# A change to a kernel

A Trainium2 kernel in raw Bass. Each change is traced through the code before it is run; then its result is given, and at the end why.

## The inputs

From the reference program:

~~~python
kernel_name = 'mk_seq_preln_d1_jaxref_r8_cb44a8'
~~~

The reference program's inputs, by name, type and shape:

~~~text
L0_attn_x: float32 [4, 1024, 128]
L0_attn_Wq: float32 [128, 128]
L0_attn_bq: float32 [128]
L0_attn_Wk: float32 [128, 128]
L0_attn_bk: float32 [128]
L0_attn_Wv: float32 [128, 128]
L0_attn_bv: float32 [128]
L0_attn_Wo: float32 [128, 128]
L0_attn_bo: float32 [128]
L0_attn_m: float32 [16]
L0_ffn_router_w: float32 [16, 128]
L0_ffn_gate_up_proj: float32 [16, 128, 256]
L0_ffn_down_proj: float32 [16, 128, 128]
L0_ffn_shared_gate_w: float32 [512, 128]
L0_ffn_shared_up_w: float32 [512, 128]
L0_ffn_shared_down_w: float32 [128, 512]
~~~

## The kernel

This version passes the check below. Parts that the changes do not touch are left out, as marked.

~~~python
from contextlib import ExitStack
import numpy as np
import concourse.bass as bass
from concourse import mybir
ALU = mybir.AluOpType
ACT = mybir.ActivationFunctionType
AX = mybir.AxisListType
F32 = mybir.dt.float32
F32R = mybir.dt.float32r
I32 = mybir.dt.int32
P = 128
def build_block(nc, x, Wq, bq, Wk, bk, Wv, bv, Wo, bo, m, router_w, gate_up, down, shared_gate, shared_up,
                shared_down, out):
    B, S, D = x.shape
    HEADS = m.shape[0]
    HD = D // HEADS
    E, _, F2 = gate_up.shape
    F = F2 // 2
    SF = shared_gate.shape[0]
    T = B * S
    NT = T // P
    TB = S // P
    Q = 4
    NQ = NT // Q
    QB = TB // Q
    KC = SF // P
    NG = -(-(NT + E - 1) // Q)
    SLOT_TILES = NG * Q
    SLOTS = SLOT_TILES * P
    QKV = 3 * D
    W = D + 1
    QRING = 2
    RING = 3
    EPS = 1e-5
    EC = 4
    C1 = 5
    ZERO_LOADS = 8
    ZW = SLOT_TILES * W // ZERO_LOADS
    POOL_FINAL = NQ - 2
    POOL_QUADS = 6
    assert D == P and F == P and QB == 2 and NG == 12 and KC == 4
    x_slots = nc.dram_tensor("x_slots", (SLOTS, W), F32, kind="Internal").ap()
    y_rows = nc.dram_tensor("y_rows", (1 + T + SLOTS, D), F32, kind="Internal").ap()
    x_rows = x.rearrange("b (j p) d -> p (b j) d", p=P)
    out_rows = out.rearrange("b (j p) d -> p (b j) d", p=P)
    with ExitStack() as ctx:
        def sb(name, shape, dt=F32):
            return ctx.enter_context(nc.sbuf_tensor(name, shape, dt))
        def sem(name):
            return ctx.enter_context(nc.semaphore(name))
        xres = sb("xres", [P, NT, D])
        h_rows = sb("h_rows", [P, NT, W])
# ... lines 53 to 58 left out
        mv2 = sb("mv2", [P, NT, 2])
        rs2 = sb("rs2", [P, NT])
        w_o = sb("w_o", [P, D])
        ident = sb("ident", [P, P])
        before = sb("before", [P, P])
# ... lines 64 to 73 left out
        s_act = sb("s_act", [P, 2, 512])
        s_spl = sb("s_spl", [P, 2, 2, 512], F32R)
        yT = sb("yT", [P, 512])
        top = sb("top", [P, NT])
        score = sb("score", [P, NT])
        cnt = sb("cnt", [P, E])
        tot_i = sb("tot_i", [P, E], I32)
        til_i = sb("til_i", [P, E], I32)
        til = sb("til", [P, E])
        til_end = sb("til_end", [P, E])
        base = sb("base", [P, E])
        pos_f = sb("pos_f", [P, NT])
        pos = sb("pos", [P, NT], I32)
        eid_f = sb("eid_f", [1, SLOT_TILES])
        eid = sb("eid", [1, NG + 3, 2, Q], I32)
        rank_key = sb("rank_key", [P, NT, E])
        free_row = sb("free_row", [P, SLOT_TILES])
        run_mask = sb("run_mask", [P, E, NT])
        tile_no = sb("tile_no", [1, SLOT_TILES, E])
        with ExitStack() as attention:
            def sb_a(name, shape, dt=F32):
                return attention.enter_context(nc.sbuf_tensor(name, shape, dt))
            w_raw = sb_a("w_raw", [P, 2, EC, F2])
            qkv = sb_a("qkv", [P, QRING, Q, QKV])
# ... lines 98 to 119 left out
        xg = sb("xg", [P, 2, Q, W])
        eg_act = sb("eg_act", [P, 2, Q, F])
        e_act = sb("e_act", [P, 2, Q, F])
        yg = sb("yg", [P, SLOT_TILES, D])
        home = sb("home", [P, SLOT_TILES], I32)
        away = sb("away", [P, SLOT_TILES])
        key = sb("key", [P, NT, E])
        ktop = sb("ktop", [P, NT])
        hot = sb("hot", [P, E, NT])
        run = sb("run", [P, E, NT])
        past = sb("past", [1, SLOT_TILES, E])
        bank = [ctx.enter_context(nc.psum_tensor(f"bank{i}", [P, 512], F32)) for i in range(4)]
        pair = ctx.enter_context(nc.psum_tensor("quad_banks", [P, 4, 512], F32))
        ps_xT, ps_qy, ps_vk, ps_log = bank
        ps_yT, ps_y = bank[0], bank[1]
        ps_gT, ps_aT, ps_yg = bank[3], bank[1], bank[2]
# ... lines 136 to 143 left out
        k_col, k_id, k_pool = sem("k_col"), sem("k_id"), sem("k_pool")
        z_done, zero_st = sem("z_done"), sem("zero_st")
        dch = sem("dch")
# ... lines 147 to 150 left out
        xT_mm, xT_sb = sem("xT_mm"), sem("xT_sb")
        qkv_mm, qkv_sb, sq_done, ss_done = sem("qkv_mm"), sem("qkv_sb"), sem("sq_done"), sem("ss_done")
# ... lines 153 to 155 left out
        qT_mm, qT_sb, y_mm, x1_rdy = sem("qT_mm"), sem("qT_sb"), sem("y_mm"), sem("x1_rdy")
        var2, std2, rstd2, h_rdy = sem("var2"), sem("std2"), sem("rstd2"), sem("h_rdy")
        su_mm, su_cp, su_lo, log_mm = sem("su_mm"), sem("su_cp"), sem("su_lo"), sem("log_mm")
        hT_hi_rdy, hT_rdy = sem("hT_hi_rdy"), sem("hT_rdy")
        top_rdy, score_rdy, hs_rdy, cnt_rdy, cnt_mm, pos_rdy, eid_rdy = (
            sem("top_rdy"), sem("score_rdy"), sem("hs_rdy"), sem("cnt_rdy"), sem("cnt_mm"), sem("pos_rdy"),
            sem("eid_rdy"))
        hs_pool, scat = sem("hs_pool"), sem("scat")
        s_gu_mm, s_silu, s_act_rdy, s_hi, s_spl_rdy, s_dn_mm = (
            sem("s_gu_mm"), sem("s_silu"), sem("s_act_rdy"), sem("s_hi"), sem("s_spl_rdy"), sem("s_dn_mm"))
        yT_sb, yT_mm, y_free = sem("yT_sb"), sem("yT_mm"), sem("y_free")
        xg_ld = [sem("xg_ld0"), sem("xg_ld1")]
        gT_mm, gT_sb, e_gu_mm, e_silu, e_act_rdy = (
            sem("gT_mm"), sem("gT_sb"), sem("e_gu_mm"), sem("e_silu"), sem("e_act_rdy"))
# ... lines 170 to 176 left out
        def tiles(c):
            return range(Q * c, Q * c + Q)
        STEPS = NQ + 3
        SPLIT_STEPS = (2, 4, 6, 8)
        def live(c):
            return 0 <= c < NQ
        def attended(s):
            return [c for c in range(NQ) if min(c + 3, NQ + 1) == s]
        def turned(s):
            return [c for c in range(NQ) if min(c + 4, NQ + 2) == s]
# ... lines 187 to 189 left out
        turn_no = {turn: n + 1 for n, turn in enumerate(turns)}
        def slots(dram, g):
            return dram[bass.ds(g * (Q * P), Q * P), :].rearrange("(j p) d -> p j d", p=P)
        def gate_up_banks(par):
            return pair[:, 2 * par:2 * par + 2, :].rearrange("p a (b n) -> p (a b) n", b=2)
# ... lines 195 to 209 left out
        def _(sp):
# ... lines 211 to 235 left out
            def load_group(g, par):
                sp.dma_start(xg[:, par], slots(x_slots, g)).then_inc(xg_ld[par], 16)
            def experts(i, par, stages=(3, 2, 1, 0)):
                g = i * 2 + par
                if 0 in stages:
                    if not (isinstance(i, int) and g < 2):
                        sp.wait_ge(gT_mm, g - 1)
                        sp.wait_ge(home_rdy, g - 1)
                    load_group(g, par)
# ... lines 245 to 249 left out
            for c in range(NQ):
                sp.dma_start(h_rows[:, Q * c:Q * c + Q, 0:D], y_home[:, Q * c:Q * c + Q, :]).then_inc(ld_y[c], 16)
            for c in range(NQ):
                if c < POOL_FINAL:
# ... lines 254 to 259 left out
        def _(pool):
            g = nc.gpsimd
            g.memset(eps_col[:], EPS)
            g.memset(zero_col[:], 0.0).then_inc(k_col, 1)
            g.memset(ident[:], 0.0)
            g.memset(before[:], 1.0)
            g.memset(ones[:], 1.0)
            g.memset(head_mask[:], 1.0)
            g.memset(run_mask[:], 1.0)
            g.memset(w_raw[:, 1], 0.0).then_inc(z_done, 1)
            pool.wait_ge(z_done, 1)
            g.affine_select(out=ident[:], in_=ident[:], compare_op=ALU.not_equal, fill=1.0, base=0,
                            pattern=[[-1, P]], channel_multiplier=1).then_inc(k_id, 1)
            g.affine_select(out=before[:], in_=before[:], compare_op=ALU.is_gt, fill=0.0, base=0,
                            pattern=[[1, P]], channel_multiplier=-1)
            g.affine_select(out=head_mask[:], in_=head_mask[:], compare_op=ALU.is_ge, fill=0.0, base=0,
                            pattern=[[-HD, HEADS], [0, HD]], channel_multiplier=1).then_inc(k_pool, 1)
            g.affine_select(out=run_mask[:], in_=run_mask[:], compare_op=ALU.not_equal, fill=0.0, base=0,
                            pattern=[[0, E], [1, NT]], channel_multiplier=0)
            g.iota(h_rows[:, :, D], pattern=[[P, NT]], base=1, channel_multiplier=1,
                   allow_small_or_imprecise_dtypes=True).then_inc(k_ids, 1)
            g.iota(free_row[:], pattern=[[P, SLOT_TILES]], base=1 + T, channel_multiplier=1,
                   allow_small_or_imprecise_dtypes=True).then_inc(k_ids, 1)
            g.iota(rank_key[:], pattern=[[0, NT], [-1, E]], base=E, channel_multiplier=0,
                   allow_small_or_imprecise_dtypes=True)
            g.iota(tile_no[:], pattern=[[1, SLOT_TILES], [0, E]], base=0, channel_multiplier=0,
                   allow_small_or_imprecise_dtypes=True)
            pool.wait_ge(k_pool, 1)
            g.affine_select(out=head_mask[:], in_=head_mask[:], compare_op=ALU.is_ge, fill=0.0, base=HD - 1,
                            pattern=[[HD, HEADS], [0, HD]], channel_multiplier=-1).then_inc(k_pool, 1)
            def scale_heads(c, col, r_col, done):
                pool.wait_ge(rn_rdy, c + 1)
                v = qkv[:, c % QRING, :, col:col + D].rearrange("p j (n d) -> p j n d", d=HD)
                r = rn[:, c % 2, :, r_col:r_col + HEADS].unsqueeze(3).broadcast_to([P, Q, HEADS, HD])
                g.tensor_tensor(v, v, r, ALU.mult).then_inc(done, 1)
            def add_bo(c):
                if c == 0:
                    pool.wait_ge(ld_wo, 16 * 2)
                pool.wait_ge(var1, c + 1)
                pool.wait_ge(xT_mm, turn_no["x", c])
                r = xres[:, Q * c:Q * c + Q, :]
                g.tensor_tensor(r, r, b_o[:].unsqueeze(1).broadcast_to([P, Q, D]), ALU.add).then_inc(bo_add, 1)
            def hT_lo(c):
                pool.wait_ge(hT_hi_rdy, c + 1)
                g.tensor_tensor(hT[:, 1, 512 * c:512 * c + 512], hT_raw[:, c % 2],
                                hT[:, 0, 512 * c:512 * c + 512].bitcast(F32), ALU.subtract).then_inc(hT_rdy, 1)
            def split_lo(n):
                e = slice(n * EC, n * EC + EC)
                pool.wait_ge(we_hi, n + 1)
                g.tensor_tensor(w_gu[:, 1, e, :], w_raw[:, n % 2], w_gu[:, 0, e, :].bitcast(F32), ALU.subtract
                                ).then_inc(we_lo, 1)
            for s in range(STEPS):
                if live(s - 1):
                    scale_heads(s - 1, 2 * D, HEADS, v_rdy)
                    scale_heads(s - 1, 0, 0, q_rdy)
                for c in turned(s):
                    hT_lo(c)
                if live(s - 1):
                    add_bo(s - 1)
                if s in SPLIT_STEPS:
                    split_lo(SPLIT_STEPS.index(s))
            pool.wait_ge(score_rdy, 1)
            pool.wait_ge(xT_mm, 2 * NQ)
            for c in range(POOL_QUADS):
                t = slice(Q * c, Q * c + Q)
                g.tensor_tensor(h_rows[:, t, 0:D], h_rows[:, t, 0:D], score[:, t].unsqueeze(2).broadcast_to([P, Q, D]), ALU.mult
                                ).then_inc(hs_pool, 1)
            pool.wait_ge(zero_st, 16 * ZERO_LOADS)
            pool.wait_ge(pos_rdy, 1)
            pool.wait_ge(k_ids, 2)
            for t in range(NT):
                if t < Q * POOL_QUADS:
                    pool.wait_ge(hs_pool, t // Q + 1)
                else:
                    pool.wait_ge(hs_rdy, t - Q * POOL_QUADS + 1)
                g.indirect_dma_start(out=x_slots, out_offset=bass.IndirectOffsetOnAxis(ap=pos[:, t:t + 1], axis=0),
                                     in_=h_rows[:, t, :], in_offset=None).then_inc(scat, 16)
            for g_no in range(NG):
                pool.wait_ge(home_rdy, g_no + 1)
                pool.wait_ge(yg_rdy, g_no + 1)
                for n in range(Q * g_no, Q * g_no + Q):
                    g.indirect_dma_start(out=y_rows, out_offset=bass.IndirectOffsetOnAxis(ap=home[:, n:n + 1], axis=0),
                                         in_=yg[:, n, :], in_offset=None).then_inc(back, 16)
            for c in range(POOL_FINAL):
                pool.wait_ge(ld_y[c], 16)
                pool.wait_ge(y_free, c + 2)
                r = xres[:, Q * c:Q * c + Q, :]
                g.tensor_tensor(r, r, h_rows[:, Q * c:Q * c + Q, 0:D], ALU.add).then_inc(fin_pool, 1)
        @block.scalar
        def _(act):
            a = nc.scalar
            act.dma_start(m_col[:], m.unsqueeze(1).broadcast_to([HEADS, HD])).then_inc(ld_m, 16)
            for dst, src in ((w_qkv[:, 0:D], Wq), (w_qkv[:, D:2 * D], Wk), (w_qkv[:, 2 * D:QKV], Wv)):
                act.dma_start(dst, src).then_inc(ld_wa, 16)
            act.wait_ge(xT_mm, turn_no["x", 0])
            a.copy(xT[:, 0], ps_xT[:]).then_inc(xT_sb, 1)
            act.wait_ge(ld_m, 16)
# ... lines 357 to 359 left out
            a.activation(m_tmp[:, 3:4], m_tmp[:, 2:3], ACT.Exp, bias=zero_col[:],
                         scale=-float(np.log(S))).then_inc(ach, 1)
            def std(dst, mv, var, done, c):
                t = slice(Q * c, Q * c + Q)
                act.wait_ge(var, c + 1)
                a.activation(dst[:, t], mv[:, t, 1], ACT.Sqrt, bias=eps_col[:], scale=1.0).then_inc(done, 1)
            def norm_h(c):
                act.wait_ge(rstd2, c + 1)
                for t in tiles(c):
                    last = a.activation(h_rows[:, t, 0:D], xres[:, t, :], ACT.Identity, bias=nm2[:, t:t + 1],
                                        scale=rs2[:, t:t + 1])
                last.then_inc(h_rdy, 1)
            def xT_copy(c):
                act.wait_ge(xT_mm, turn_no["x", c])
                if c >= 2:
                    act.wait_ge(qkv_mm, 2 * (c - 1))
                a.copy(xT[:, c % 2], ps_xT[:]).then_inc(xT_sb, 1)
            def hT_hi(c):
                act.wait_ge(xT_mm, turn_no["h", c])
                if c >= 2:
                    act.wait_ge(hT_rdy, c - 1)
                a.copy(hT_raw[:, c % 2], ps_xT[:]).then_inc(xT_sb, 1)
                act.wait_ge(xT_sb, turn_no["h", c])
                a.copy(hT[:, 0, 512 * c:512 * c + 512], hT_raw[:, c % 2]).then_inc(hT_hi_rdy, 1)
            def square(c):
                act.wait_ge(qkv_sb, 2 * (c + 1))
                if c >= 1:
                    act.wait_ge(ss_done, c)
                a.activation(sq[:], qkv[:, c % QRING, :, 0:2 * D], ACT.Square).then_inc(sq_done, 1)
            def head_norms(c):
                act.wait_ge(ssum, c + 1)
                if c >= 2:
                    act.wait_ge(q_rdy, c - 1)
                a.activation(rn[:, c % 2], ss[:, c % 2], ACT.Sqrt).then_inc(nrm, 1)
            def qT_copy(c):
                act.wait_ge(qT_mm, c + 1)
                if c >= RING:
                    act.wait_ge(y_mm, c - RING + 1)
                a.copy(qT[:, c % RING], ps_qy[:]).then_inc(qT_sb, 1)
            def wb_copy(b):
                act.wait_ge(wb_mm, b + 1)
                if b >= 2:
                    act.wait_ge(y_mm, QB * (b - 1))
                a.copy(wb[:, b % 2], ps_vk[:, D:2 * D]).then_inc(wb_rdy, 1)
            def split_hi(n):
                act.wait_ge(ld_we[n], 16)
                a.copy(w_gu[:, 0, n * EC:n * EC + EC, :], w_raw[:, n % 2]).then_inc(we_hi, 1)
            def weights_hi(n):
                act.wait_ge(su_mm, n + 1)
                dst = (sgT, suT, sdT, rwT)[n][:, 0]
                a.copy(dst, setup_bank[:, 0:dst.shape[1]]).then_inc(su_cp, 1)
            def silu_shared(c, k):
                n = c * KC + k
                act.wait_ge(s_gu_mm, n + 1)
                a.activation(sg_act[:, k % 2], pair[:, 2 * (k % 2)], ACT.Silu).then_inc(s_silu, 1)
            def hi_shared(c, k):
                act.wait_ge(s_act_rdy, c * KC + k + 1)
                if not (isinstance(c, int) and c == 0 and k < 2):
                    act.wait_ge(s_dn_mm, c * KC + k - 1)
                a.copy(s_spl[:, k % 2, 0], s_act[:, k % 2]).then_inc(s_hi, 1)
# ... lines 420 to 423 left out
            for s in range(STEPS):
# ... lines 425 to 432 left out
                if 1 <= s < 5:
                    weights_hi(s - 1)
                if live(s):
                    square(s)
                if live(s - 1):
                    qT_copy(s - 1)
                for c in attended(s):
                    std(rs2, mv2, var2, std2, c)
                if s >= 1 and live(s + 1):
                    xT_copy(s + 1)
                if live(s):
                    head_norms(s)
                for c in attended(s):
                    norm_h(c)
                if live(s - 1) and (s - 1) % 2:
                    wb_copy((s - 1) // 2)
            silu_shared(0, 1)
            hi_shared(0, 0)
            silu_shared(0, 2)
            hi_shared(0, 1)
            act.wait_ge(top_rdy, 1)
            a.activation(score[:], top[:], ACT.Sigmoid).then_inc(score_rdy, 1)
            act.wait_ge(score_rdy, 1)
            act.wait_ge(xT_mm, 2 * NQ)
            for t in range(Q * POOL_QUADS, NT):
                a.activation(h_rows[:, t, 0:D], h_rows[:, t, 0:D], ACT.Copy, scale=score[:, t:t + 1]).then_inc(hs_rdy, 1)
            silu_shared(0, 3)
            hi_shared(0, 2)
            def yT_copy(c):
                act.wait_ge(s_dn_mm, (c + 1) * KC)
                a.copy(yT[:], ps_yT[:]).then_inc(yT_sb, 1)
# ... lines 464 to 499 left out
        def _(dve):
            v = nc.vector
            links = [0]
            def link(ins):
                links[0] += 1
                ins.then_inc(dch, 1)
                dve.wait_ge(dch, links[0])
            def stats(c, st, mv, done):
                for t in tiles(c):
                    last = v.bn_stats(st[:, t, :], xres[:, t, :])
                link(last)
                for t in tiles(c):
                    last = v.bn_aggr(mv[:, t, :], st[:, t, :])
                last.then_inc(done, 1)
            def x_stats(c):
                dve.wait_ge(ld_x[c], 16)
                stats(c, st1, mv1, var1)
            def x_scales(c):
                t = slice(Q * c, Q * c + Q)
                dve.wait_ge(std1, c + 1)
                v.reciprocal(rs1[:, t], rs1[:, t]).then_inc(rstd1, 1)
            def h_scales(c):
                t = slice(Q * c, Q * c + Q)
                dve.wait_ge(std2, c + 1)
                link(v.reciprocal(rs2[:, t], rs2[:, t]))
                v.scalar_tensor_tensor(out=nm2[:, t], in0=mv2[:, t, 0], scalar=-1.0, in1=rs2[:, t], op0=ALU.mult,
                                       op1=ALU.mult).then_inc(rstd2, 1)
            def take_qkv(c):
                if c == 0:
# ... lines 529 to 533 left out
                for j, t in enumerate(tiles(c)):
# ... lines 535 to 538 left out
                    if j % 2:
                        last.then_inc(qkv_sb, 1)
            def head_sums(c):
                dve.wait_ge(sq_done, c + 1)
                if c >= 2:
                    dve.wait_ge(nrm, c - 1)
                v.tensor_reduce(ss[:, c % 2], sq[:].rearrange("p j (n d) -> p j n d", d=HD), AX.X, ALU.add
                                ).then_inc(ss_done, 1)
                dve.wait_ge(ss_done, c + 1)
                v.tensor_scalar(ss[:, c % 2], ss[:, c % 2], 1e-24, None, ALU.max).then_inc(ssum, 1)
            def inv_norms(c):
                dve.wait_ge(nrm, c + 1)
                v.reciprocal(rn[:, c % 2], rn[:, c % 2]).then_inc(rn_rdy, 1)
            def mask_vk(b):
                dve.wait_ge(vk_mm, QB * (b + 1))
                if b >= 2:
                    dve.wait_ge(wb_mm, b - 1)
                v.tensor_tensor(vkm[:, b % 2], ps_vk[:, 0:D], head_mask[:], ALU.mult).then_inc(vkm_rdy, 1)
            def add_attn(c):
                dve.wait_ge(y_mm, c + 1)
                dve.wait_ge(bo_add, c + 1)
                r = xres[:, Q * c:Q * c + Q, :]
                v.tensor_tensor(r, ps_qy[:].rearrange("p (j d) -> p j d", d=D), r, ALU.add).then_inc(x1_rdy, 1)
                dve.wait_ge(x1_rdy, c + 1)
                stats(c, st2, mv2, var2)
            def weights_lo(n):
                dve.wait_ge(su_cp, n + 1)
                w = (sgT, suT, sdT, rwT)[n]
                v.tensor_tensor(w[:, 1], setup_bank[:, 0:w.shape[2]], w[:, 0].bitcast(F32), ALU.subtract
                                ).then_inc(su_lo, 1)
            def act_shared(c, k):
                dve.wait_ge(s_silu, c * KC + k + 1)
                if not (isinstance(c, int) and c == 0 and k < 2):
                    dve.wait_ge(s_spl_rdy, c * KC + k - 1)
                v.tensor_tensor(s_act[:, k % 2], pair[:, 2 * (k % 2) + 1], sg_act[:, k % 2], ALU.mult
                                ).then_inc(s_act_rdy, 1)
            def lo_shared(c, k):
                dve.wait_ge(s_hi, c * KC + k + 1)
                v.tensor_tensor(s_spl[:, k % 2, 1], s_act[:, k % 2], s_spl[:, k % 2, 0].bitcast(F32), ALU.subtract
                                ).then_inc(s_spl_rdy, 1)
            dve.wait_ge(k_id, 1)
            v.tensor_scalar(center[:], ident[:], -1.0 / D, None, ALU.add).then_inc(center_rdy, 1)
            x_stats(0)
            dve.wait_ge(ach, 1)
# ... lines 583 to 586 left out
            for s in range(STEPS):
                if live(s):
                    take_qkv(s)
                if s == 0:
                    dve.wait_ge(ach, 2)
                    dve.wait_ge(k_pool, 2)
                    link(v.tensor_scalar(head_mask[:], head_mask[:], m_tmp[:, 3:4], None, ALU.mult))
                for c in attended(s):
                    add_attn(c)
                if live(s - 1) and (s - 1) % 2:
                    mask_vk((s - 1) // 2)
                if 1 <= s < 5:
                    weights_lo(s - 1)
                if live(s):
                    head_sums(s)
                if live(s + 1):
                    x_scales(s + 1)
                for c in attended(s):
                    h_scales(c)
                if live(s + 2):
                    x_stats(s + 2)
                if live(s):
                    inv_norms(s)
            v.engine_nop().then_inc(y_free, 1)
            act_shared(0, 0)
            act_shared(0, 1)
            lo_shared(0, 0)
            dve.wait_ge(log_mm, NQ)
            dve.wait_ge(k_pool, 2)
            logits = ps_log[:].rearrange("p (t e) -> p t e", e=E)
            v.tensor_reduce(top[:], logits, AX.X, ALU.max).then_inc(top_rdy, 1)
            dve.wait_ge(top_rdy, 1)
            link(v.tensor_tensor(key[:], logits, top[:].unsqueeze(2).broadcast_to([P, NT, E]), ALU.is_equal))
            link(v.tensor_tensor(key[:], key[:], rank_key[:], ALU.mult))
            link(v.tensor_reduce(ktop[:], key[:], AX.X, ALU.max))
            link(v.tensor_tensor(hot[:].rearrange("p e t -> p t e"), key[:],
                                 ktop[:].unsqueeze(2).broadcast_to([P, NT, E]), ALU.is_equal))
            v.tensor_reduce(cnt[:], hot[:], AX.X, ALU.add).then_inc(cnt_rdy, 1)
            link(v.tensor_tensor_scan(run[:].rearrange("p e t -> p (e t)"), run_mask[:].rearrange("p e t -> p (e t)"),
                                      hot[:].rearrange("p e t -> p (e t)"), 0.0, ALU.mult, ALU.add))
            act_shared(0, 2)
            lo_shared(0, 1)
            dve.wait_ge(cnt_mm, 1)
            link(v.tensor_scalar(tot_i[:], ps_vk[:, 32:32 + E], float(P - 1), None, ALU.add))
            link(v.tensor_scalar(til_i[:], tot_i[:], P.bit_length() - 1, None, ALU.logical_shift_right))
            link(v.tensor_copy(til[:], til_i[:]))
            link(v.tensor_tensor_scan(til_end[:], ones[:, 0:E], til[:], 0.0, ALU.mult, ALU.add))
            link(v.tensor_tensor(base[:], til_end[:], til[:], ALU.subtract))
            link(v.tensor_scalar(base[:], base[:], float(P), -1.0, ALU.mult, ALU.add))
            link(v.tensor_tensor(base[:], ps_vk[:, 0:E], base[:], ALU.add))
            link(v.tensor_tensor(run[:], run[:], base[:].unsqueeze(2).broadcast_to([P, E, NT]), ALU.add))
            link(v.tensor_tensor(run[:], run[:], hot[:], ALU.mult))
            link(v.tensor_reduce(pos_f[:], run[:].rearrange("p e t -> p t e"), AX.X, ALU.add))
            v.tensor_copy(pos[:], pos_f[:]).then_inc(pos_rdy, 1)
            act_shared(0, 3)
            lo_shared(0, 2)
            link(v.tensor_tensor(past[:], til_end[0:1, :].unsqueeze(1).broadcast_to([1, SLOT_TILES, E]), tile_no[:],
                                 ALU.is_le))
            link(v.tensor_reduce(eid_f[:], past[:], AX.X, ALU.add))
            v.tensor_scalar(eid[:, 3:NG + 3, 0], eid_f[:].rearrange("o (g j) -> o g j", j=Q), float(E - 1), float(D), ALU.min,
                            ALU.mult).then_inc(eid_rdy, 1)
            v.tensor_scalar(eid[:, 1:NG + 1, 1], eid_f[:].rearrange("o (g j) -> o g j", j=Q), float(E - 1), float(D), ALU.min,
                            ALU.mult).then_inc(eid_rdy, 1)
            def add_shared(c):
                dve.wait_ge(yT_mm, c + 1)
                r = xres[:, bass.ds(c * Q, Q), :]
                v.tensor_tensor(r, ps_y[:].rearrange("p (j d) -> p j d", d=D), r, ALU.add).then_inc(y_free, 1)
            def shared(lo, hi):
                if lo > 0:
# ... lines 656 to 674 left out
            def experts(i, par, stages=(3, 2, 1, 0)):
                g = i * 2 + par
                if 0 in stages:
                    dve.wait_ge(xg_ld[par], (i + 1) * 16)
                    here = bass.ds(g * Q, Q)
                    v.scalar_tensor_tensor(out=away[:, here], in0=xg[:, par, :, D], scalar=0.0, in1=free_row[:, here],
                                           op0=ALU.is_equal, op1=ALU.mult).then_inc(away_rdy, 1)
                    dve.wait_ge(away_rdy, g + 1)
                    v.tensor_tensor(home[:, here], xg[:, par, :, D], away[:, here], ALU.add).then_inc(home_rdy, 1)
                    dve.wait_ge(gT_hi, g + 1)
                    v.tensor_tensor(xgT[:, par, 1], ps_gT[:], xgT[:, par, 0].bitcast(F32), ALU.subtract
                                    ).then_inc(gT_sb, 1)
                if 1 in stages:
                    dve.wait_ge(e_silu, g)
                    v.tensor_tensor(e_act[:, (par - 1) % 2], gate_up_banks((par - 1) % 2)[:, :, F:F2],
                                    eg_act[:, (par - 1) % 2], ALU.mult).then_inc(e_act_rdy, 1)
                if 2 in stages:
                    dve.wait_ge(aT_mm, g - 1)
# ... lines 693 to 697 left out
            for c in range(POOL_FINAL, NQ):
                dve.wait_ge(ld_y[c], 16)
                r = xres[:, Q * c:Q * c + Q, :]
                v.tensor_tensor(r, r, h_rows[:, Q * c:Q * c + Q, 0:D], ALU.add).then_inc(fin, 1)
        @block.tensor
        def _(pe):
            te = nc.tensor
            pe.wait_ge(k_id, 1)
            def center_weights():
                pe.wait_ge(center_rdy, 1)
                pe.wait_ge(ld_wa, 16 * 3)
                te.matmul(pair[:, 0, 0:QKV], center[:], w_qkv[:], start=True, stop=True).then_inc(wc_mm, 1)
            def turn(src, kind, c):
                n = turn_no[kind, c]
                if kind == "x":
                    pe.wait_ge(ld_x[c], 16)
                else:
                    pe.wait_ge(h_rdy, c + 1)
                if n > 1:
                    pe.wait_ge(xT_sb, n - 1)
                for j, t in enumerate(tiles(c)):
                    last = te.transpose(ps_xT[:, P * j:P * j + P], src[:, t, 0:D], ident[:])
                last.then_inc(xT_mm, 1)
            def project(c):
                if c == 0:
                    pe.wait_ge(wc_rdy, 1)
                pe.wait_ge(xT_sb, turn_no["x", c])
                for j in range(Q):
                    if j % 2 == 0 and c >= 1:
                        pe.wait_ge(qkv_sb, 2 * (c - 1) + j // 2 + 1)
                    last = te.matmul(pair[:, j, 0:QKV], xT[:, c % 2, P * j:P * j + P], w_c[:], start=True, stop=True)
                    if j % 2:
                        last.then_inc(qkv_mm, 1)
            def v_by_k(c):
                b, h = divmod(c, QB)
                if h == 0 and b >= 1:
                    pe.wait_ge(wb_rdy, b)
                pe.wait_ge(v_rdy, c + 1)
                for j in range(Q):
                    last = te.matmul(ps_vk[:, 0:D], qkv[:, c % QRING, j, 2 * D:QKV], qkv[:, c % QRING, j, D:2 * D],
                                     start=(h == 0 and j == 0), stop=(h == QB - 1 and j == Q - 1))
                last.then_inc(vk_mm, 1)
            def fold_wo(b):
                if b == 0:
                    pe.wait_ge(ld_wo, 16 * 2)
                pe.wait_ge(vkm_rdy, b + 1)
                te.matmul(ps_vk[:, D:2 * D], vkm[:, b % 2], w_o[:], start=True, stop=True).then_inc(wb_mm, 1)
            def turn_q(c):
                pe.wait_ge(q_rdy, c + 1)
                if c >= 2:
                    pe.wait_ge(x1_rdy, c - 1)
                if c >= 1:
                    pe.wait_ge(qT_sb, c)
                for j in range(Q):
                    last = te.transpose(ps_qy[:, P * j:P * j + P], qkv[:, c % QRING, j, 0:D], ident[:])
                last.then_inc(qT_mm, 1)
            def attend(c):
                pe.wait_ge(qT_sb, min(c + 2, NQ))
                pe.wait_ge(wb_rdy, c // QB + 1)
                if c >= 1:
                    pe.wait_ge(x1_rdy, c)
                for j in range(Q):
                    last = te.matmul(ps_qy[:, P * j:P * j + P], qT[:, c % RING, P * j:P * j + P], wb[:, c // QB % 2],
                                     start=True, stop=True)
                last.then_inc(y_mm, 1)
            def split_product(out, lhs, rhs):
                te.matmul(out, lhs[:, 0], rhs[:, 0], start=True, stop=False)
                te.matmul(out, lhs[:, 0], rhs[:, 1], start=False, stop=False)
                return te.matmul(out, lhs[:, 1], rhs[:, 0], start=False, stop=True)
            def route(c):
                pe.wait_ge(hT_rdy, c + 1)
                for t in tiles(c):
                    last = split_product(ps_log[:, E * t:E * t + E], hT[:, :, P * t:P * t + P], rwT)
                last.then_inc(log_mm, 1)
            def turn_weights(n):
                if n == 0:
                    pe.wait_ge(ld_ws, 16 * 4)
                else:
                    pe.wait_ge(su_lo, n)
                if n == 3:
                    last = te.transpose(setup_bank[:, 0:E], rw_in[:], ident[0:E, 0:E])
                else:
                    for k in range(KC):
                        src = (sg_in[:, k, :], su_in[:, k, :], sd_in[:, P * k:P * k + P])[n]
                        last = te.transpose(setup_bank[:, P * k:P * k + P], src, ident[:])
                last.then_inc(su_mm, 1)
            def gate_up_shared(c, k):
                n = c * KC + k
                if not (isinstance(c, int) and n < 2):
                    pe.wait_ge(s_act_rdy, n - 1)
                h = hT[:, :, bass.ds(c * 512, 512)]
                split_product(pair[:, 2 * (k % 2)], sgT[:, :, P * k:P * k + P], h)
                split_product(pair[:, 2 * (k % 2) + 1], suT[:, :, P * k:P * k + P], h).then_inc(s_gu_mm, 1)
            def down_shared(c, k):
                pe.wait_ge(s_spl_rdy, c * KC + k + 1)
                if k == 0 and not (isinstance(c, int) and c == 0):
                    pe.wait_ge(yT_sb, c)
                w, h = sdT[:, :, D * k:D * k + D], s_spl[:, k % 2]
                te.matmul(ps_yT[:], w[:, 0], h[:, 0], start=(k == 0), stop=False)
                te.matmul(ps_yT[:], w[:, 1], h[:, 0], start=False, stop=False)
                te.matmul(ps_yT[:], w[:, 0], h[:, 1], start=False, stop=(k == KC - 1)).then_inc(s_dn_mm, 1)
            turn(xres, "x", 0)
            turn(xres, "x", 1)
            center_weights()
            for s in range(STEPS):
                if live(s):
                    project(s)
                for c in attended(s):
                    if c == NQ - 1:
                        pe.wait_ge(qkv_sb, 2 * NQ)
                        gate_up_shared(0, 0)
                    attend(c)
                    if c == NQ - 2:
                        turn(h_rows, "h", c - 1)
                if s != NQ + 1:
                    for c in turned(s):
                        turn(h_rows, "h", c)
                        if c >= NQ - 2:
                            gate_up_shared(0, c - NQ + 3)
                if live(s - 1):
                    v_by_k(s - 1)
                    turn_q(s - 1)
                if s >= 1 and live(s + 1):
                    turn(xres, "x", s + 1)
                if s < 4:
                    turn_weights(s)
                for c in turned(s):
                    if c == 0:
                        pe.wait_ge(su_lo, 4)
                    route(c)
                if live(s - 1) and (s - 1) % 2:
                    fold_wo((s - 1) // 2)
            down_shared(0, 0)
            pe.wait_ge(cnt_rdy, 1)
            te.matmul(ps_vk[:, 0:E], before[:], cnt[:], start=True, stop=True)
            te.matmul(ps_vk[:, 32:32 + E], ones[:], cnt[:], start=True, stop=True).then_inc(cnt_mm, 1)
            gate_up_shared(0, 3)
            down_shared(0, 1)
            def turn_y(c, first=False):
                pe.wait_ge(yT_sb, c + 1)
                pe.wait_ge(y_free, c + 1)
                for j in range(Q):
                    last = te.transpose(ps_y[:, P * j:P * j + P], yT[:, P * j:P * j + P], ident[:])
                last.then_inc(yT_mm, 1)
# ... lines 842 to 861 left out
            def columns(g, which):
                _, vals = nc.values_load_multi_w_load_instructions(
                    eid_flat[0:1, bass.ds((g * 2 + which) * Q, Q)], engines=(mybir.EngineType.PE,), min_val=0,
                    max_val=(E - 1) * D,
                    skip_runtime_bounds_check_because="VectorE made them as D * min(a count of experts, E - 1)")
                return vals
# ... lines 868 to 909 left out
_INS = ["L0_attn_x", "L0_attn_Wq", "L0_attn_bq", "L0_attn_Wk", "L0_attn_bk", "L0_attn_Wv", "L0_attn_bv", "L0_attn_Wo",
        "L0_attn_bo", "L0_attn_m", "L0_ffn_router_w", "L0_ffn_gate_up_proj", "L0_ffn_down_proj",
        "L0_ffn_shared_gate_w", "L0_ffn_shared_up_w", "L0_ffn_shared_down_w"]
def kernel(**inputs):
    import concourse.bacc as bacc
    from concourse.bass_utils import run_bass_kernel_spmd
    nc = bacc.Bacc("TRN2", target_bir_lowering=False, num_devices=1)
    arrays = {name: np.ascontiguousarray(inputs[name]) for name in _INS}
    args = [nc.dram_tensor(name, a.shape, F32, kind="ExternalInput").ap() for name, a in arrays.items()]
    out = nc.dram_tensor("out", arrays["L0_attn_x"].shape, F32, kind="ExternalOutput").ap()
    build_block(nc, *args, out)
    return run_bass_kernel_spmd(nc, [arrays], core_ids=[0]).results[0]["out"]
~~~

## The check

Each version is built for the chip and then run in the instruction-level simulator with its race detector on. The run must end, and the outputs must be finite and agree with the reference within bounds. A version can fail by a data race, a semaphore race, a deadlock, NaN or inf, wrong values, a read of memory that it has not written, or a refusal by the build. The simulator fills memory that was never written with NaN and refuses most reads of bytes that still belong to an earlier tile. The race detector takes semaphore waits and drains, with what follows from them, as order. Queue order serves between TensorE's matmuls and transposes, except in the row-tile case below; on another engine it does not order a compute instruction's write after an earlier compute instruction's read, whatever the distance. It also counts as data races, when nothing orders them, two engines on one PSUM bank and 32-partition quadrant, reads included; two matmuls from different row tiles of one tiling mode into one bank and quadrant; and two Pool instructions in which different Q7 cores both read or both write the same 16 partitions, the cores being counted from each operand's start partition. A wait on an engine's compute instruction covers its earlier compute instructions. Most reads of SBUF or PSUM bytes last written under another tensor's name are refused, padding included.

## Change 1, to the kernel above

~~~diff
--- before.py
+++ after.py
@@ -37,7 +37,7 @@
     ZERO_LOADS = 8
     ZW = SLOT_TILES * W // ZERO_LOADS
     POOL_FINAL = NQ - 2
-    POOL_QUADS = 6
+    EARLY = NQ - 2
     assert D == P and F == P and QB == 2 and NG == 12 and KC == 4
     x_slots = nc.dram_tensor("x_slots", (SLOTS, W), F32, kind="Internal").ap()
     y_rows = nc.dram_tensor("y_rows", (1 + T + SLOTS, D), F32, kind="Internal").ap()
@@ -77,18 +77,26 @@
         top = sb("top", [P, NT])
         score = sb("score", [P, NT])
         cnt = sb("cnt", [P, E])
+        cnt_part = sb("cnt_part", [P, 2, E])
         tot_i = sb("tot_i", [P, E], I32)
         til_i = sb("til_i", [P, E], I32)
         til = sb("til", [P, E])
         til_end = sb("til_end", [P, E])
-        base = sb("base", [P, E])
-        pos_f = sb("pos_f", [P, NT])
+        base = sb("base", [P, 2, E])
+        ahead = sb("ahead", [P, NT])
+        first = sb("first", [P, NT])
         pos = sb("pos", [P, NT], I32)
         eid_f = sb("eid_f", [1, SLOT_TILES])
         eid = sb("eid", [1, NG + 3, 2, Q], I32)
         rank_key = sb("rank_key", [P, NT, E])
         free_row = sb("free_row", [P, SLOT_TILES])
-        run_mask = sb("run_mask", [P, E, NT])
+        PARTS = (slice(0, Q * EARLY), slice(Q * EARLY, NT))
+        sizes = [part.stop - part.start for part in PARTS]
+        run_mask = [sb(f"run_mask{i}", [P, E, n]) for i, n in enumerate(sizes)]
+        ktop = [sb(f"ktop{i}", [P, n]) for i, n in enumerate(sizes)]
+        hot = [sb(f"hot{i}", [P, E, n]) for i, n in enumerate(sizes)]
+        run = [sb(f"run{i}", [P, E, n]) for i, n in enumerate(sizes)]
+        key = [r[:].rearrange("p e t -> p (e t)").rearrange("p (t e) -> p t e", e=E) for r in run]
         tile_no = sb("tile_no", [1, SLOT_TILES, E])
         with ExitStack() as attention:
             def sb_a(name, shape, dt=F32):
@@ -123,10 +131,6 @@
         yg = sb("yg", [P, SLOT_TILES, D])
         home = sb("home", [P, SLOT_TILES], I32)
         away = sb("away", [P, SLOT_TILES])
-        key = sb("key", [P, NT, E])
-        ktop = sb("ktop", [P, NT])
-        hot = sb("hot", [P, E, NT])
-        run = sb("run", [P, E, NT])
         past = sb("past", [1, SLOT_TILES, E])
         bank = [ctx.enter_context(nc.psum_tensor(f"bank{i}", [P, 512], F32)) for i in range(4)]
         pair = ctx.enter_context(nc.psum_tensor("quad_banks", [P, 4, 512], F32))
@@ -265,7 +269,8 @@
             g.memset(before[:], 1.0)
             g.memset(ones[:], 1.0)
             g.memset(head_mask[:], 1.0)
-            g.memset(run_mask[:], 1.0)
+            for mask in run_mask:
+                g.memset(mask[:], 1.0)
             g.memset(w_raw[:, 1], 0.0).then_inc(z_done, 1)
             pool.wait_ge(z_done, 1)
             g.affine_select(out=ident[:], in_=ident[:], compare_op=ALU.not_equal, fill=1.0, base=0,
@@ -274,8 +279,9 @@
                             pattern=[[1, P]], channel_multiplier=-1)
             g.affine_select(out=head_mask[:], in_=head_mask[:], compare_op=ALU.is_ge, fill=0.0, base=0,
                             pattern=[[-HD, HEADS], [0, HD]], channel_multiplier=1).then_inc(k_pool, 1)
-            g.affine_select(out=run_mask[:], in_=run_mask[:], compare_op=ALU.not_equal, fill=0.0, base=0,
-                            pattern=[[0, E], [1, NT]], channel_multiplier=0)
+            for mask, n in zip(run_mask, sizes):
+                g.affine_select(out=mask[:], in_=mask[:], compare_op=ALU.not_equal, fill=0.0, base=0,
+                                pattern=[[0, E], [1, n]], channel_multiplier=0)
             g.iota(h_rows[:, :, D], pattern=[[P, NT]], base=1, channel_multiplier=1,
                    allow_small_or_imprecise_dtypes=True).then_inc(k_ids, 1)
             g.iota(free_row[:], pattern=[[P, SLOT_TILES]], base=1 + T, channel_multiplier=1,
@@ -308,30 +314,35 @@
                 pool.wait_ge(we_hi, n + 1)
                 g.tensor_tensor(w_gu[:, 1, e, :], w_raw[:, n % 2], w_gu[:, 0, e, :].bitcast(F32), ALU.subtract
                                 ).then_inc(we_lo, 1)
+            def scale_h(c):
+                t = slice(Q * c, Q * c + Q)
+                pool.wait_ge(score_rdy, 1)
+                pool.wait_ge(xT_mm, turn_no["h", c])
+                g.tensor_tensor(h_rows[:, t, 0:D], h_rows[:, t, 0:D], score[:, t].unsqueeze(2).broadcast_to([P, Q, D]),
+                                ALU.mult).then_inc(hs_pool, 1)
             for s in range(STEPS):
                 if live(s - 1):
                     scale_heads(s - 1, 2 * D, HEADS, v_rdy)
                     scale_heads(s - 1, 0, 0, q_rdy)
                 for c in turned(s):
+                    if c >= EARLY:
+                        scale_h(2 * (c - EARLY))
+                        scale_h(2 * (c - EARLY) + 1)
                     hT_lo(c)
                 if live(s - 1):
                     add_bo(s - 1)
                 if s in SPLIT_STEPS:
                     split_lo(SPLIT_STEPS.index(s))
-            pool.wait_ge(score_rdy, 1)
-            pool.wait_ge(xT_mm, 2 * NQ)
-            for c in range(POOL_QUADS):
-                t = slice(Q * c, Q * c + Q)
-                g.tensor_tensor(h_rows[:, t, 0:D], h_rows[:, t, 0:D], score[:, t].unsqueeze(2).broadcast_to([P, Q, D]), ALU.mult
-                                ).then_inc(hs_pool, 1)
+            for c in range(2 * (NQ - EARLY), EARLY):
+                scale_h(c)
             pool.wait_ge(zero_st, 16 * ZERO_LOADS)
-            pool.wait_ge(pos_rdy, 1)
             pool.wait_ge(k_ids, 2)
             for t in range(NT):
-                if t < Q * POOL_QUADS:
+                pool.wait_ge(pos_rdy, 1 if t < Q * EARLY else 2)
+                if t < Q * EARLY:
                     pool.wait_ge(hs_pool, t // Q + 1)
                 else:
-                    pool.wait_ge(hs_rdy, t - Q * POOL_QUADS + 1)
+                    pool.wait_ge(hs_rdy, t - Q * EARLY + 1)
                 g.indirect_dma_start(out=x_slots, out_offset=bass.IndirectOffsetOnAxis(ap=pos[:, t:t + 1], axis=0),
                                      in_=h_rows[:, t, :], in_offset=None).then_inc(scat, 16)
             for g_no in range(NG):
@@ -408,6 +419,9 @@
                 act.wait_ge(su_mm, n + 1)
                 dst = (sgT, suT, sdT, rwT)[n][:, 0]
                 a.copy(dst, setup_bank[:, 0:dst.shape[1]]).then_inc(su_cp, 1)
+            def take_scores(i):
+                act.wait_ge(top_rdy, i + 1)
+                a.activation(score[:, PARTS[i]], top[:, PARTS[i]], ACT.Sigmoid).then_inc(score_rdy, 1)
             def silu_shared(c, k):
                 n = c * KC + k
                 act.wait_ge(s_gu_mm, n + 1)
@@ -436,25 +450,28 @@
                     square(s)
                 if live(s - 1):
                     qT_copy(s - 1)
-                for c in attended(s):
-                    std(rs2, mv2, var2, std2, c)
+                if attended(s):
+                    std(rs2, mv2, var2, std2, attended(s)[0])
                 if s >= 1 and live(s + 1):
                     xT_copy(s + 1)
                 if live(s):
                     head_norms(s)
-                for c in attended(s):
-                    norm_h(c)
+                if attended(s):
+                    norm_h(attended(s)[0])
+                if s == NQ + 1:
+                    std(rs2, mv2, var2, std2, NQ - 1)
+                    norm_h(NQ - 1)
+                    take_scores(0)
                 if live(s - 1) and (s - 1) % 2:
                     wb_copy((s - 1) // 2)
             silu_shared(0, 1)
             hi_shared(0, 0)
             silu_shared(0, 2)
             hi_shared(0, 1)
-            act.wait_ge(top_rdy, 1)
-            a.activation(score[:], top[:], ACT.Sigmoid).then_inc(score_rdy, 1)
-            act.wait_ge(score_rdy, 1)
+            take_scores(1)
+            act.wait_ge(score_rdy, 2)
             act.wait_ge(xT_mm, 2 * NQ)
-            for t in range(Q * POOL_QUADS, NT):
+            for t in range(Q * EARLY, NT):
                 a.activation(h_rows[:, t, 0:D], h_rows[:, t, 0:D], ACT.Copy, scale=score[:, t:t + 1]).then_inc(hs_rdy, 1)
             silu_shared(0, 3)
             hi_shared(0, 2)
@@ -591,8 +608,8 @@
                     dve.wait_ge(ach, 2)
                     dve.wait_ge(k_pool, 2)
                     link(v.tensor_scalar(head_mask[:], head_mask[:], m_tmp[:, 3:4], None, ALU.mult))
-                for c in attended(s):
-                    add_attn(c)
+                if attended(s):
+                    add_attn(attended(s)[0])
                 if live(s - 1) and (s - 1) % 2:
                     mask_vk((s - 1) // 2)
                 if 1 <= s < 5:
@@ -601,29 +618,49 @@
                     head_sums(s)
                 if live(s + 1):
                     x_scales(s + 1)
-                for c in attended(s):
-                    h_scales(c)
+                if attended(s):
+                    h_scales(attended(s)[0])
+                if s == NQ + 1:
+                    add_attn(NQ - 1)
+                    h_scales(NQ - 1)
                 if live(s + 2):
                     x_stats(s + 2)
                 if live(s):
                     inv_norms(s)
             v.engine_nop().then_inc(y_free, 1)
+            logits = ps_log[:].rearrange("p (t e) -> p t e", e=E)
+            def choose(i):
+                t, n = PARTS[i], sizes[i]
+                dve.wait_ge(log_mm, t.stop // Q)
+                v.tensor_reduce(top[:, t], logits[:, t, :], AX.X, ALU.max).then_inc(top_rdy, 1)
+                dve.wait_ge(top_rdy, i + 1)
+                link(v.tensor_tensor(key[i], logits[:, t, :], top[:, t].unsqueeze(2).broadcast_to([P, n, E]),
+                                     ALU.is_equal))
+                link(v.tensor_tensor(key[i], key[i], rank_key[:, t, :], ALU.mult))
+                link(v.tensor_reduce(ktop[i][:], key[i], AX.X, ALU.max))
+                link(v.tensor_tensor(hot[i][:].rearrange("p e t -> p t e"), key[i],
+                                     ktop[i][:].unsqueeze(2).broadcast_to([P, n, E]), ALU.is_equal))
+                link(v.tensor_reduce(cnt_part[:, i], hot[i][:], AX.X, ALU.add))
+            def count_ahead(i):
+                link(v.tensor_tensor_scan(run[i][:].rearrange("p e t -> p (e t)"),
+                                          run_mask[i][:].rearrange("p e t -> p (e t)"),
+                                          hot[i][:].rearrange("p e t -> p (e t)"), 0.0, ALU.mult, ALU.add))
+                link(v.tensor_tensor(run[i][:], run[i][:], hot[i][:], ALU.mult))
+                link(v.tensor_reduce(ahead[:, PARTS[i]], run[i][:].rearrange("p e t -> p t e"), AX.X, ALU.add))
+            def place(i):
+                link(v.tensor_tensor(run[i][:], hot[i][:], base[:, i].unsqueeze(2).broadcast_to([P, E, sizes[i]]),
+                                     ALU.mult))
+                link(v.tensor_reduce(first[:, PARTS[i]], run[i][:].rearrange("p e t -> p t e"), AX.X, ALU.add))
+                v.tensor_tensor(pos[:, PARTS[i]], first[:, PARTS[i]], ahead[:, PARTS[i]], ALU.add).then_inc(pos_rdy, 1)
+            dve.wait_ge(k_pool, 2)
+            choose(0)
             act_shared(0, 0)
             act_shared(0, 1)
             lo_shared(0, 0)
-            dve.wait_ge(log_mm, NQ)
-            dve.wait_ge(k_pool, 2)
-            logits = ps_log[:].rearrange("p (t e) -> p t e", e=E)
-            v.tensor_reduce(top[:], logits, AX.X, ALU.max).then_inc(top_rdy, 1)
-            dve.wait_ge(top_rdy, 1)
-            link(v.tensor_tensor(key[:], logits, top[:].unsqueeze(2).broadcast_to([P, NT, E]), ALU.is_equal))
-            link(v.tensor_tensor(key[:], key[:], rank_key[:], ALU.mult))
-            link(v.tensor_reduce(ktop[:], key[:], AX.X, ALU.max))
-            link(v.tensor_tensor(hot[:].rearrange("p e t -> p t e"), key[:],
-                                 ktop[:].unsqueeze(2).broadcast_to([P, NT, E]), ALU.is_equal))
-            v.tensor_reduce(cnt[:], hot[:], AX.X, ALU.add).then_inc(cnt_rdy, 1)
-            link(v.tensor_tensor_scan(run[:].rearrange("p e t -> p (e t)"), run_mask[:].rearrange("p e t -> p (e t)"),
-                                      hot[:].rearrange("p e t -> p (e t)"), 0.0, ALU.mult, ALU.add))
+            count_ahead(0)
+            choose(1)
+            v.tensor_tensor(cnt[:], cnt_part[:, 0], cnt_part[:, 1], ALU.add).then_inc(cnt_rdy, 1)
+            count_ahead(1)
             act_shared(0, 2)
             lo_shared(0, 1)
             dve.wait_ge(cnt_mm, 1)
@@ -631,13 +668,12 @@
             link(v.tensor_scalar(til_i[:], tot_i[:], P.bit_length() - 1, None, ALU.logical_shift_right))
             link(v.tensor_copy(til[:], til_i[:]))
             link(v.tensor_tensor_scan(til_end[:], ones[:, 0:E], til[:], 0.0, ALU.mult, ALU.add))
-            link(v.tensor_tensor(base[:], til_end[:], til[:], ALU.subtract))
-            link(v.tensor_scalar(base[:], base[:], float(P), -1.0, ALU.mult, ALU.add))
-            link(v.tensor_tensor(base[:], ps_vk[:, 0:E], base[:], ALU.add))
-            link(v.tensor_tensor(run[:], run[:], base[:].unsqueeze(2).broadcast_to([P, E, NT]), ALU.add))
-            link(v.tensor_tensor(run[:], run[:], hot[:], ALU.mult))
-            link(v.tensor_reduce(pos_f[:], run[:].rearrange("p e t -> p t e"), AX.X, ALU.add))
-            v.tensor_copy(pos[:], pos_f[:]).then_inc(pos_rdy, 1)
+            link(v.tensor_tensor(base[:, 0], til_end[:], til[:], ALU.subtract))
+            link(v.tensor_scalar(base[:, 0], base[:, 0], float(P), -1.0, ALU.mult, ALU.add))
+            link(v.tensor_tensor(base[:, 0], ps_vk[:, 0:E], base[:, 0], ALU.add))
+            link(v.tensor_tensor(base[:, 1], cnt_part[:, 0], base[:, 0], ALU.add))
+            place(0)
+            place(1)
             act_shared(0, 3)
             lo_shared(0, 2)
             link(v.tensor_tensor(past[:], til_end[0:1, :].unsqueeze(1).broadcast_to([1, SLOT_TILES, E]), tile_no[:],
@@ -803,17 +839,17 @@
                 if live(s):
                     project(s)
                 for c in attended(s):
-                    if c == NQ - 1:
-                        pe.wait_ge(qkv_sb, 2 * NQ)
-                        gate_up_shared(0, 0)
                     attend(c)
                     if c == NQ - 2:
                         turn(h_rows, "h", c - 1)
-                if s != NQ + 1:
+                if s == NQ + 1:
+                    pe.wait_ge(qkv_sb, 2 * NQ)
+                    gate_up_shared(0, 0)
+                else:
                     for c in turned(s):
                         turn(h_rows, "h", c)
-                        if c >= NQ - 2:
-                            gate_up_shared(0, c - NQ + 3)
+                        if c == NQ - 2:
+                            gate_up_shared(0, 1)
                 if live(s - 1):
                     v_by_k(s - 1)
                     turn_q(s - 1)
@@ -821,12 +857,15 @@
                     turn(xres, "x", s + 1)
                 if s < 4:
                     turn_weights(s)
+                if s == NQ:
+                    fold_wo(NQ // QB - 1)
                 for c in turned(s):
                     if c == 0:
                         pe.wait_ge(su_lo, 4)
                     route(c)
-                if live(s - 1) and (s - 1) % 2:
+                if live(s) and s >= 1 and (s - 1) % 2:
                     fold_wo((s - 1) // 2)
+            gate_up_shared(0, 2)
             down_shared(0, 0)
             pe.wait_ge(cnt_rdy, 1)
             te.matmul(ps_vk[:, 0:E], before[:], cnt[:], start=True, stop=True)
~~~

### Trace

1. Hunks in order.
- `POOL_QUADS` becomes `EARLY = NQ - 2`.
- New `cnt_part`, `ahead`, `first`; `base` is `[P, 2, E]`; `run_mask`, `ktop`, `hot`, `run` split into two parts and are allocated before the attention scope; `key` is a view of `run`.
- The old `key`, `ktop`, `hot`, `run` are removed.
- Pool: memset and `affine_select` per mask.
- Pool: `scale_h` (`score_rdy`, `xT_mm`, `hs_pool`), partly inside the step loop; the scatter waits `pos_rdy` 1 or 2.
- ScalarE: `take_scores(i)` (`top_rdy`, `score_rdy`); `std`/`norm_h` reordered; `score_rdy` wait of 2.
- VectorE: `add_attn`/`h_scales` reordered; `choose`, `count_ahead`, `place` (`log_mm`, `ps_log` = bank 3, `cnt_rdy`, `pos_rdy`).
- TensorE: `gate_up_shared(0, 0)`, `gate_up_shared(0, 2)` and the last `fold_wo` move.

2. Constants. `QB == 2` gives TB = 8. `ps_log[:]` of 512 columns is viewed as `(t e)`, so NT·E = 512; `NG == 12` needs NT + E − 1 in 45..48, and NT is a multiple of TB. NT = 32, E = 16 fits (47). NQ = 8, EARLY = 6, STEPS = 11, PARTS are tiles 0:24 and 24:32. `attended`: s = 3..8 gives c = 0..5, s = 9 gives 6, 7. `turned`: s = 4..9 gives c = 0..5, s = 10 gives 6, 7.

3. Space and operands. `hot` and `run` (2 KiB each per partition) and `ktop` (128 B) now live during attention; `cnt_part`, `base`, `ahead`, `first` add about 320 B net. The other allocations are left out, so the total cannot be formed. `pos` is int32 in SBUF, written by VectorE from two fp32 SBUF inputs on partitions 0..127; each `choose` instruction has at most one PSUM tensor input, `logits`. `key[i]` is an access pattern on `run{i}`, so it is written and read under one name.

4. First writers. `run_mask[i]`: memset before `z_done`, select before the second `k_pool` increment, and `dve.wait_ge(k_pool, 2)` precedes `choose(0)` and covers the earlier Pool instructions, `rank_key` included. `cnt_part[:, i]` is written by a linked reduce before the `cnt` add. The scan overwrites `run[i]` after the linked read of `key[i]`. `place(0)` ends unlinked, but `place(1)` touches `run1` and columns 24:32 only. These close.

5. Values. `ahead` is the inclusive per-partition count inside the part; `first` is `base[:, i]` of the chosen expert; `base[:, 1] = cnt_part[:, 0] + base[:, 0]` adds the tokens of part 0. The sum equals the old `run + base` masked by `hot`.

6. Counts. `fold_wo`: s = 2, 4, 6 give b = 0, 1, 2, and `s == NQ` gives b = 3, so `wb_mm` reaches 4. At s = 8 it waits `vkm_rdy` 4 from `mask_vk(3)`, which waits `vk_mm` 8 from `v_by_k(7)` earlier in the same step. `scale_h`: c = 6 runs 0, 1; c = 7 runs 2, 3; `range(4, 6)` runs 4, 5; `hs_pool` rises 1..6 in quad order, matching `t // Q + 1`. Each waits `turn_no["h", c]` before overwriting the rows the transpose read. `hs_rdy` reaches 8 for t = 24..31.

7. Is there a cycle at s = 9? TensorE: `attend(6)`, `turn(h, 5)`, `attend(7)` (`x1_rdy` 7), `gate_up_shared(0, 0)`, `route(5)` (`hT_rdy` 6). VectorE: `add_attn(6)` needs `y_mm` 7, `h_scales(6)` needs `std2` 7, `add_attn(7)` needs `y_mm` 8, `h_scales(7)` needs `std2` 8, then `choose(0)` needs `log_mm` 6. ScalarE: `std(6)`, `norm_h(6)`, `std(7)`, `norm_h(7)`, `take_scores(0)`. The calls of `hT_hi` and `silu_shared(0, 0)` are in left-out lines; the unchanged lines at the head of the step come before these in any one step. In the printed lines each wait is met by an instruction that does not depend on the waiter.

8. Is there a cycle at s = 10 and after? Pool `scale_h(0)` needs `score_rdy` 1, from step 9. `route(7)` needs `hT_rdy` 8, which needs no VectorE work beyond `top_rdy` 1. `gate_up_shared(0, 2)` needs `s_act_rdy` 1 from `act_shared(0, 0)`, directly after `choose(0)`. `choose(1)` needs `log_mm` 8 and follows `lo_shared(0, 0)`, fed by `hi_shared(0, 0)`, which ScalarE issues before `silu_shared(0, 2)`. `take_scores(1)` follows. No deadlock shows.

9. Bank 0. `down_shared(0, 0)` writes `ps_yT`, the bank of `ps_xT`; the preceding `route(7)` waited `hT_rdy` 8, behind `hT_hi(7)` and its copy out of `ps_xT`. Ordered.

10. Bank 3, the new early read. `choose(0)` reads `logits[:, 0:24, :]`, columns 0..383 of `ps_log`, twice: the `tensor_reduce(top[:, t], ...)` with `.then_inc(top_rdy, 1)`, then the `is_equal` `tensor_tensor(key[i], logits[:, t, :], ...)`, which increments only `dch`. `dve.wait_ge(log_mm, 6)` orders both after `route(5)`. `route(6)` then writes columns 384..447 and `route(7)` columns 448..511, on all 128 partitions. The Trainium skill, page "PSUM — Partial Sum Buffer", states that two engines on one bank and quadrant collide even at disjoint columns, and the check counts this as a race. Is `route(6)` ordered after both reads?

11. First read. `route(6)` waits `hT_rdy` 7. Pool issues `hT_lo(6)` after `scale_h(0)`, which waits `score_rdy` 1; `take_scores(0)` waits `top_rdy` 1. That chain orders the `top` reduce before `route(6)`.

12. Second read. The `is_equal` comes after the instruction that raised `top_rdy`, and a wait covers only earlier instructions. `dch` is waited on by VectorE alone. The next VectorE increment another engine can see is `s_act_rdy` 1, from `act_shared(0, 0)`. TensorE's waits before `route(6)` at s = 10: `h_rdy` 7 and 8 (behind `rstd2`, earlier than `choose(0)`), `xT_sb`, and `hT_rdy` 7; `gate_up_shared(0, 1)` has n < 2 and skips its wait. The removed call `gate_up_shared(0, c - NQ + 3)` at c = 7 carried `pe.wait_ge(s_act_rdy, 1)` ahead of `route(6)`; that call now stands after the loop, behind both routes. ScalarE first waits on `s_act_rdy` in `hi_shared(0, 0)`, after its loop, and Pool has no such wait before `hT_lo(6)`. So no printed wait orders the VectorE `is_equal` read of bank 3 against the matmuls of `route(6)`.

13. Remaining places. `choose(1)` waits `log_mm` 8, after all routes. `score` columns 24:32 are written while Pool reads columns 0:24, disjoint SBUF bytes. `top_rdy`, `score_rdy` and `pos_rdy` each have one incrementing engine and two ordered increments, so each wait value has one meaning.

14. Weighing. No deadlock, wrong value or unwritten read shows. A space refusal would come first but is only possible, since the total cannot be formed. The missing order of step 12 is structural and holds on every schedule. The forecast is a data race on PSUM bank 3, between the `is_equal` read in `choose(0)` and the `route(6)` matmuls.

Verdict before the run: it fails with a data race (chance of passing: 7 in 100).

### Result

The version failed with a data race.

~~~text
PsumBankConflict: PSUM bank conflict (core 0): PE WRITE(bank3) and the earlier DVE READ(bank3) both use PSUM bank 3, partitions 0-31, and nothing orders them: the earlier instruction is DVE instruction #231 and engine PE is only synchronized with DVE instructions through #230.
Prior Instruction I-1494 : DVE TensorTensor wait:S[top_rdy]>=1 out=[dt.float32@run0_set:[[384, 128], [1, 384]]] in=[dt.float32@bank3_set:[[512, 128], [1, 384]], dt.float32@top_set:[[32, 128], [1, 24], [0, 16]]] op=AluOpType.is_equal  update:S[dch]++1
Current Instruction I-2262 :  PE Matmult wait:S[hT_rdy]>=7 out=[dt.float32@bank3_set+384:[[512, 128], [1, 16]]] in=[dt.float32r@rwT_set:[[32, 128], [1, 16]], dt.float32r@hT_set+3072:[[8192, 128], [1, 128]]] start_tensor_calc=True stop_tensor_calc=False tile_size=(128, 128) tile_position=(0, 0) 
~~~

## Trying a fix

Step 12 found it: DVE #231 is the `is_equal` read in `choose(0)`, PE is synchronized only through #230, the `top` reduce, and writes bank3+384 in `route(6)`. `s_act_rdy` 1 follows that read, so waiting for it before `route(6)` supplies the order without a new semaphore.

~~~diff
--- before.py
+++ after.py
@@ -863,4 +863,6 @@
                     if c == 0:
                         pe.wait_ge(su_lo, 4)
+                    if c == EARLY:
+                        pe.wait_ge(s_act_rdy, 1)
                     route(c)
                 if live(s) and s >= 1 and (s - 1) % 2:
~~~

`act_shared(0, 0)` stands after `choose(0)`, so its increment covers both reads of bank 3, and `route(7)` follows the same wait. The new risk is a cycle: `choose(0)` needs only `log_mm` 6, and `s_silu` 1 comes from a left-out call fed by `gate_up_shared(0, 0)` at step 9. The kernel before the change waited for the same count before `route(6)`, so a cycle is unlikely. A later fault hidden by this one remains possible. Chance of passing: 88 in 100.

The patched version passed the check.

The run confirms that `s_act_rdy` 1 orders the read before `route(6)` and closes no cycle; a chip did not run it. The fault is cured with more order than needed: `route(6)` and `route(7)` now wait for the rest of `choose(0)` and for `act_shared(0, 0)`, so that overlap is given up. The forecast leaned on a left-out call of `silu_shared(0, 0)`. No further place to mend shows: `choose(1)` waits `log_mm` 8.

## Why change 1 failed

The deciding rule is the check's: two engines on one PSUM bank and quadrant need an order, whatever the columns. The Trainium skill, page "PSUM — Partial Sum Buffer", states the same. In the kernel before the change, this `is_equal` read stood behind `dve.wait_ge(log_mm, NQ)`, after every route.

A chip would be harmed whenever the two overlap in time (not run): by that page the collision raises an error status, and colliding reads mostly return wrong data, here the expert choice.

The trace in hindsight. The forecast before the run was right. Steps 10, 11 and 12 decided it and hold. Step 12's remark on the removed `gate_up_shared` wait named an order that would have served after the change too, and the patched version restores it with a wait of its own; before the change `dve.wait_ge(log_mm, NQ)` protected the read. Steps 7, 8, 9 and 12 rested on left-out calls of `hT_hi` and `silu_shared(0, 0)`. Step 2 inferred NT = 32 and E = 16; the access patterns in the message bear both out. The space doubt of steps 3 and 14 is settled, since the kernel built. The trace named no second fault, and the patched version passed with the other changed lines left alone.

To carry over. When a PSUM read is moved earlier so that matmuls still write other columns of the same bank and quadrant, list every reader there and check that the next matmul's wait chain reaches the last reader, not only the first one that raises a semaphore.
